# A change to a kernel

A Trainium2 kernel in raw Bass. Each change is traced through the code before it is run; then its result is given, and at the end why.

## The kernel

This version passes the check below. Parts that the changes do not touch are left out, as marked.

~~~python
from contextlib import ExitStack
import concourse.bass as bass
from concourse import mybir
F32 = mybir.dt.float32
F16 = mybir.dt.float16
I32 = mybir.dt.int32
I16 = mybir.dt.int16
U32 = mybir.dt.uint32
ALU = mybir.AluOpType
ACT = mybir.ActivationFunctionType
AX_X = mybir.AxisListType.X
P = 128
EPS = 1e-5
SQUARES = 10
# ... lines 15 to 20 stand in the diff
ALL_ONE = dict(allow_small_or_imprecise_dtypes=True)
class Count:
    def __init__(self):
        self.n = 0
    def up(self, by=1):
        self.n += by
        return self.n
def gnn_moe_kernel(nc, x, x_cols, x_cols_last, src, dst, w_root, w_neigh, b_gnn, rw1, rb1, rw2, rb2,
                   ew1, eb1, ew2, eb2, ew3, eb3, out):
    N, D = x.shape
    E = src.shape[0]
    NE, _, HID = ew1.shape
    RH = rw1.shape[1]
    KD = D // P
    KH = HID // P
# ... lines 36 to 46 left out
    RT = P // R8
    GG = -(-((TH * P + 2 * NB * (R8 - 1)) // R8) // P)
    HI = GG * R8
    UNIT, UNITS = 2, 4
    assert UNIT * UNITS == RT and UNIT == 2
    NT = ((E + NB * (R8 - 1)) // R8 + NB * (UNIT - 1) + RT - UNIT) // RT
    MIX = NB
    PER = (NT - MIX) // MIX
    STEP_ROWS, STEP_COLS = MIX + 1, PER + UNITS
    order = [t for q in range(MIX) for t in (*range(NT - 1 - PER * q, NT - 1 - PER * (q + 1), -1), q)]
# ... lines 57 to 61 left out
    steps = [(g, t, u) for g, t in enumerate(order) for u in (range(UNITS) if t < MIX else (None,))]
    NSTEP = len(steps)
# ... lines 64 to 66 left out
    W1 = D + 2
    W2 = 2 * D
# ... lines 69 to 74 left out
    SLOTS = 24
    RING = (16, 12)
    BT = 13
    BY_BN, XSET = 25, 4
# ... lines 79 to 86 left out
    HR, XS = 1, 3
    YB, YG, XR = 4, 6, 4
    SPREAD = 64
    IN_PASS, PIECE = 10, 8
# ... lines 91 to 93 left out
    with ExitStack() as ctx:
        def sb(name, shape, dt=F32):
            return ctx.enter_context(nc.sbuf_tensor(name, shape, dt))
        def sem(name):
            return ctx.enter_context(nc.semaphore(name))
# ... lines 99 to 147 left out
        rows1 = arena[:, 0:SLOTS * W1].rearrange("p (r w) -> p r w", w=W1)
# ... lines 149 to 156 left out
        ident = sb("ident", [P, P])
        below = sb("below", [P, P])
        ones = sb("ones", [P, P])
# ... lines 160 to 168 left out
        stats = sb("stats", [P, NB, 6])
# ... lines 170 to 190 left out
        banks = ctx.enter_context(nc.psum_tensor("ps", [P, 8 * 512], F32))
        ps = [banks[:, i * 512:(i + 1) * 512] for i in range(8)]
# ... lines 193 to 241 left out
        groups = [range(g, min(g + GROUP, NB)) for g in range(0, NB, GROUP)]
# ... lines 243 to 255 left out
        REC = W12 + KH * D + D
# ... lines 257 to 277 left out
        r1 = carve(KD, RH)
        r2 = carve(NE)
        NBR = 2 * NE * KH + 1
        bias_rows = carve(P)[0:NBR, :]
        row_b2 = carve(NE)[0:1, :]
        wide_b2 = carve(NE)
        bias_cols = carve(NBR)
        br1 = bias_cols[:, 2 * NE * KH:NBR]
# ... lines 286 to 323 left out
        h_again = late[:, 0:HR * GROUP * D].rearrange("p (r b d) -> p r b d", r=HR, b=GROUP)
        row_b3 = late[0:1, GROUP * D + D:GROUP * D + D + NE * D]
        rh = late[:, HR * GROUP * D:HR * GROUP * D + GROUP * P]
        x1 = by_block[:, :, 0:D]
        xn = by_block[:, :, D:W2]
# ... lines 329 to 367 left out
        s_v = sem("vector_step")
# ... lines 369 to 399 left out
        s_row = [sem(f"row_in_{i}") for i in range(max(RING))]
        s_hot = [sem(f"edge_hot_made_{i}") for i in (1, 2)]
        s_sum = [sem(f"tile_summed_{i}") for i in (1, 2)]
        s_add = [sem(f"tile_added_{i}") for i in (1, 2)]
# ... lines 404 to 410 left out
        s_hin = [sem(f"h_again_{i}") for i in range(HR)]
        s_xin = [sem(f"x_again_{i}") for i in range(XS)]
        s_u = sem("half_product")
# ... lines 414 to 416 left out
        s_stat = sem("x1_stats_made")
        s_rw = sem("router_weights_in")
        s_ew = sem("expert_weights_in")
        s_bT = sem("biases_turned")
        s_pad = sem("route_constants_set")
        s_even = sem("half_width_tables_made")
        s_b3 = sem("last_bias_spread_by_pe")
        s_b3a = sem("last_bias_kept")
# ... lines 425 to 431 left out
        s_rha = sem("router_hidden_made")
        s_lg = sem("logits_summed")
        s_lga = sem("logits_made")
# ... lines 435 to 471 left out
        def sp_edges(e):
# ... lines 473 to 502 left out
            e.dma_start(acc[:, NB * W2 - over:NB * W2], local[:, 0:over]).then_inc(s_cleared, 16)
        def sp_x_rows(e, i):
            blocks, at_ = x_sets[i], i % 3 * XSET
# ... lines 506 to 601 left out
        def pe_edges(e):
# ... lines 603 to 650 left out
            e.matmul(ps[7][:, 0:NB2], ones[0:NB2, :], ends_t[0:NB2, :], start=True, stop=True).then_inc(s_unit_sum, 1)
# ... lines 652 to 680 left out
        def pe_centre(e, k):
# ... lines 682 to 685 left out
            out_ = ps[k].rearrange("p (m n) -> p m n", m=2)
# ... lines 687 to 709 left out
        def act_edges(e):
            for i in range(2):
                e.wait_ge(s_bkt_t, i + 1)
                e.activation(bucket_t[0:TC, i * 512:(i + 1) * 512], ps[i][0:TC, :], ACT.Copy).then_inc(s_bkt_c, 1)
# ... lines 714 to 716 left out
            for b in range(NB):
# ... lines 718 to 722 left out
                if not by_pool(b):
# ... lines 724 to 726 left out
                    e.activation(aside[made % 2], bucket_h, ACT.Abs, bias=minus[:, b:b + 1]).then_inc(s_aside, 1)
# ... lines 728 to 730 left out
                    e.activation(mask[b % MR], aside[made % 2], ACT.Relu, bias=ones[:, 0:1], scale=-1.0).then_inc(s_maska, 1)
# ... lines 732 to 748 left out
        def act_stats(e, i):
# ... lines 750 to 752 left out
            for b in blocks:
                row = x_rows[:, x_slot[b], :]
                e.activation(row, row, ACT.Copy, accum_out=stats[:, b, 0:1]).then_inc(s_asum, 1)
            sums = (i - bn_sets) * (XSET + 1) + XSET
            e.wait_ge(s_asum, sums)
            e.activation(mv[:, b0:b0 + n, 0], stats[:, b0:b0 + n, 0], ACT.Copy, scale=-1.0 / D).then_inc(s_asum, 1)
            e.wait_ge(s_asum, sums + 1)
            for b in blocks:
                row = x_rows[:, x_slot[b], :]
                e.activation(row, row, ACT.Square, bias=mv[:, b, 0:1], accum_out=stats[:, b, 1:2]).then_inc(s_asq, 1)
        def act_centred(e):
            e.wait_ge(s_unit_sum, 2)
            for k in range(KD):
                e.activation(both[:, :, k, :], ps[k].rearrange("p (m n) -> p m n", m=2), ACT.Copy).then_inc(s_wca, 1)
        def act_z(e, b):
# ... lines 768 to 772 left out
            e.activation(z_rows[:, b % ZR, :], ps[2 + b % 2][:, 0:D], ACT.Copy, scale=rstd[:, b:b + 1]).then_inc(s_z, 1)
        def z_written(i):
            return s_zout[i % 2], 16 * (i // 2 + 1)
        def act_low(e, c):
# ... lines 777 to 779 left out
            e.activation(lowpart[:, c % 2, :], ps[4 + c % 2][:, HI:2 * HI], ACT.Copy).then_inc(s_lowp, 1)
        def dve_edges(e):
# ... lines 782 to 902 left out
            e.tensor_scalar(ends_t[0:NB2, :], ident[0:NB2, 0:NB2], end_of, None, ALU.mult).then_inc(s_jump, 1)
# ... lines 904 to 906 left out
            for k in range(TW // BT):
# ... lines 908 to 919 left out
                for i, part, u in ((0, high, BY_ACT), (1, low, 0)):
                    e.tensor_tensor(paired(hot_col[:, r, u:BT, i, :]), paired(is_col[:, r, u:BT, :]),
                                    across(part, t0 + u, BT - u, HI), ALU.mult).then_inc(s_hcold, 1)
# ... lines 923 to 936 left out
        def dve_segments(e):
# ... lines 938 to 952 left out
            e.tensor_scalar(seg_i[:, :], seg[:, :], float(NB - 1), float(W2), ALU.min, ALU.mult).then_inc(s_seg, 1)
        def dve_units(e):
# ... lines 955 to 961 left out
            e.tensor_scalar(diag[0:NB2, :], ident[0:NB2, 0:NB2], key[0:NB2, :], None, ALU.mult).then_inc(s_unit, 1)
# ... lines 963 to 975 left out
        def dve_regions(e):
# ... lines 977 to 988 left out
            e.tensor_tensor(is_end[0:NB2, :], ident[0:NB2, NB - 1:NB], ident[0:NB2, NB2 - 1:NB2], ALU.add).then_inc(s_v, 1)
            e.wait_ge(s_v, v.up(5))
            e.tensor_tensor(spare_t[0:NB2, :], spare_t[0:NB2, :], wide(is_end[0:NB2, :]), ALU.mult).then_inc(s_v, 1)
            e.tensor_scalar(to_first, to_first, -float(RT), float(NT * RT), ALU.mult, ALU.add).then_inc(s_v, 1)
# ... lines 993 to 1059 left out
        def sp_list(e, i, a, z):
# ... lines 1061 to 1064 left out
            if z > whole:
                e.dma_start(loaded_tiles[0:rest, i, whole, :], tiles_of[i][whole * P:NT, :]).then_inc(came, 16)
        def dve_rsqrt(e, b0, n, made=s_v):
            var, guess, part = (nsc[:, i, b0:b0 + n] for i in range(3))
# ... lines 1069 to 1072 left out
            for shift_by, factor in ((5.0, 1.0), (0.5625, -0.5 * 0.375 ** 3)):
                e.wait_ge(s_v, v.up())
                e.tensor_tensor(part, guess, guess, ALU.mult).then_inc(s_v, 1)
                e.wait_ge(s_v, v.up())
                e.scalar_tensor_tensor(part, part, factor, var, ALU.mult, ALU.mult).then_inc(s_v, 1)
                if factor == 1.0:
                    e.wait_ge(s_v, v.up())
                    e.scalar_tensor_tensor(part, part, -10.0 / 3.0, part, ALU.add, ALU.mult).then_inc(s_v, 1)
                e.wait_ge(s_v, v.up())
                out_ = guess if factor == 1.0 else rstd[:, b0:b0 + n]
                e.scalar_tensor_tensor(out_, part, shift_by, guess, ALU.add, ALU.mult).then_inc(
# ... lines 1084 to 1086 left out
        def dve_stat(e, b):
            if b % XSET == 0:
                e.wait_ge(*x_rows_in(b // XSET))
            e.bn_stats(stats[:, b, :], x_rows[:, x_slot[b], :]).then_inc(s_bn, 1)
        def dve_variance(e):
            e.wait_ge(s_bn, BY_BN)
            for b in range(BY_BN):
                e.bn_aggr(mv[:, b, :], stats[:, b, :]).then_inc(s_v, 1)
            e.wait_ge(s_v, v.up(BY_BN))
            e.tensor_scalar(nsc[:, 0, 0:BY_BN], mv[:, 0:BY_BN, 1], EPS, None, ALU.add).then_inc(s_var, 1)
        def dve_nodes(e):
# ... lines 1098 to 1104 left out
            e.memset(rows1[:, :, D:W1], 1.0).then_inc(s_one, 1)
# ... lines 1106 to 1111 left out
        def dve_index(e, a, z):
# ... lines 1113 to 1117 left out
            from_, to_ = (0, whole * P) if a else (whole * P, NT)
            e.wait_ge(s_v, v.n)
            if a:
                e.wait_ge(s_region, 12)
                e.tensor_copy(aside_t, ci[:, 0:MIX]).then_inc(s_v, 1)
# ... lines 1123 to 1125 left out
                e.tensor_tensor(ci[:, 0:MIX], ci[:, 0:MIX], aside_t, ALU.add).then_inc(s_v, 1)
# ... lines 1127 to 1131 left out
            v.up()
        STRIDE, ROOT_AT = 6, 4
        def beside(g):
            b, at_ = divmod(g, STRIDE)
# ... lines 1136 to 1142 stand in the diff
            slot = slot_of(k, i)
            earlier_pass = len(range(slot, NT, RING[0])) if i else 0
            return s_row[slot], 16 * (earlier_pass + k // RING[i] + 1)
        def pool_pass(e, i):
# ... lines 1147 to 1154 left out
            for g, t in enumerate(order):
                slot = slot_of(g, i)
                if g >= RING[i]:
                    e.wait_ge(s_sum[i], first[g - RING[i] + 1])
                if i == 0 and t < whole * P and min(order[0:g]) >= whole * P:
                    e.wait_ge(s_idx, 2)
                row = rows2[:, slot, :] if i else rows1[:, slot, 0:D]
                e.indirect_dma_start(out=row, out_offset=None, in_=table,
                                     in_offset=bass.IndirectOffsetOnAxis(ap=idx[:, t:t + 1], axis=0)
                                     ).then_inc(s_row[slot], 16)
# ... lines 1165 to 1168 left out
        def act_pass_1(e):
            e.wait_ge(s_rP, 1)
            e.activation(bias_all, ps[6][:, 0:D], ACT.Copy).then_inc(s_rA, 1)
            for b in range(NB):
                row = pre[:, b % PR, :]
                e.wait_ge(s_pre, b + 1)
                e.activation(row, row, ACT.Relu).then_inc(s_h, 1)
                e.wait_ge(s_h, b + 1)
                e.activation(by_block[:, b, 0:D], row, ACT.Copy, scale=deg[:, b:b + 1]).then_inc(s_half, 1)
        def act_pass_2(e):
            for g in range(NT):
                slot, sq = slot_of(g, 1), RING[1] + g % SQUARES
                e.wait_ge(*landed(g, 1))
                if g >= SQUARES:
                    e.wait_ge(s_sum[1], first[g - SQUARES + 1])
                e.activation(rows2[:, sq, :], rows2[:, slot, :], ACT.Square).then_inc(s_sq, 1)
                if g == SPREAD:
                    act_spread(e)
# ... lines 1187 to 1200 stand in the diff
                    moving = rows2[part, slot:sq + 1:sq - slot, :]
                    out_ = out_.rearrange("p (a w) -> p a w", a=2)
                e.matmul(out_, hot[part, g % HOTS, :], moving, start=True, stop=True).then_inc(s_sum[i], 1)
                if s + 1 == first[g + 1]:
                    if i and g == SPREAD:
                        pe_spread(e)
                    if i:
                        for stage in beside_pe.get(g, ()):
# ... lines 1209 to 1211 left out
        def dve_places(a):
            z = min(NSTEP, a + OFFS)
            _, places = nc.values_load_multi_w_load_instructions(
                offs[0:1, a:z], engines=[mybir.EngineType.DVE], min_val=0, max_val=(NB - 1) * W2,
# ... lines 1216 to 1228 stand in the diff
                    for stage in h_at.get(s, ()):
                        dve_h(e, *stage)
# ... lines 1231 to 1237 stand in the diff
                    g, t, _ = steps[s]
                    if i:
                        e.wait_ge(s_sq, g + 1)
                    else:
                        e.wait_ge(*landed(g, 0))
                    e.tensor_scalar(hot[:, g % HOTS, :], iota[:, :], local[:, t:t + 1], None,
                                    ALU.is_equal).then_inc(s_hot[i], 1)
                if a >= 0:
# ... lines 1246 to 1252 stand in the diff
                e.matmul(ps[6][:, 0:D], ones[0:1, :], bg[:, :], start=True, stop=True).then_inc(s_rP, 1)
            if b >= 2:
                e.wait_ge(s_rA, b)
# ... lines 1256 to 1264 left out
        position = {t: g for g, t in enumerate(order)}
        most_whole = (E + (NB - 1) * (R8 - 1)) // P
        def complete_at(r):
            if r == NB - 1:
                return NT - 1
            whole_tiles = range(NT - (r + 1) * most_whole // (NB - 1), NT)
            return max(position[t] for t in (*whole_tiles, *range(r + 1)))
# ... lines 1272 to 1285 left out
        def dve_h(e, g, stage, r=None):
            b0, z = groups[g][0], groups[g][-1] + 1
            if stage == "degree":
                e.wait_ge(s_add[0], first[complete_at(z - 1) + 1])
                e.tensor_copy(deg[:, b0:z], by_block[:, b0:z, D]).then_inc(s_v, 1)
                v.up()
            elif stage == "divisor":
                e.wait_ge(s_v, v.n)
                e.tensor_scalar(rden[:, b0:z], deg[:, b0:z], 1.0, None, ALU.max).then_inc(s_v, 1)
                e.memset(by_block[:, b0:z, D:W1], 0.0).then_inc(s_v, 1)
# ... lines 1296 to 1301 left out
            else:
                if r == b0:
# ... lines 1304 to 1307 left out
                    if g >= 2:
                        e.wait_ge(s_hout[g % 2], h_written(g - 2))
                        e.wait_ge(s_half, groups[g - 2][-1] + 1)
# ... lines 1311 to 1319 left out
        def sp_block(r):
            return nc.values_load(perm[0:1, r:r + 1], engines=[mybir.EngineType.SP], min_val=0,
                                  max_val=(NB - (1 if r == NB - 1 else 2)) * D,
                                  skip_runtime_bounds_check_because="the last block has the last rank")
# ... lines 1324 to 1330 left out
        def half_of(g):
            return range(-(-len(groups[g]) // 2))
        def pair_of(g, h):
# ... lines 1334 to 1382 stand in the diff
                ticks.setdefault(t, []).append(stage)
            def x1_slowly(pair, t):
                for g in pair:
                    put(t, "x1", g)
                    for h in half_of(g):
# ... lines 1388 to 1393 stand in the diff
                    span_no[g] = len(span_of)
                span_of[pair[0]] = (groups[pair[0]][0], sum(len(groups[g]) for g in pair))
                put(t, "route", pair[0], 0)
                put(t, "route", pair[0], 1)
                t += 1
                for g in pair:
                    for h in half_of(g):
                        put(t, "norm", g, h)
                        put(t + 2, "flip", g, h)
                        t += 1
                    for step in (3, 4, 5):
                        put(t + step - 1, "route", g, step)
                    put(t + 5, "best", g)
                return t + 6
# ... lines 1408 to 1415 stand in the diff
                    put(t + 1, "lanes", s, q)
                    put(t + 2, "places", s, q)
                    t += 2
                put(t + 1, "sort", s, 12)
                return t + 2
            def gates_of(s, t):
                for i, step in enumerate((13, 14, 15)):
                    put(t + i, "sort", s, step)
                return t + 3
            t = gates_of(0, 2)
            t = x1_slowly([IN_PASS + 1], t)
            t = route_slowly([IN_PASS, IN_PASS + 1], t)
            t = x1_slowly([IN_PASS + 2], t)
            t = route_slowly([IN_PASS + 2], t)
            t = sort_slowly(1, t)
            assert t <= tile0[1] - AHEAD, (t, tile0[1])
# ... lines 1432 to 1488 left out
        def sp_records(e):
# ... lines 1490 to 1493 left out
            e.dma_start(bias_rows[0:NE * KH, :], eb1.rearrange("e (k p) -> (e k) p", p=P)).then_inc(s_rw, 16)
            e.dma_start(bias_rows[NE * KH:2 * NE * KH, :], eb2.rearrange("e (k p) -> (e k) p", p=P)).then_inc(s_rw, 16)
            e.dma_start(bias_rows[2 * NE * KH:NBR, :], rb1.rearrange("(a n) -> a n", a=1)).then_inc(s_rw, 16)
            e.dma_start(row_b2, rb2.rearrange("(a n) -> a n", a=1)).then_inc(s_rw, 16)
            e.dma_start(r1, rw1.rearrange("(k p) n -> p k n", p=P)).then_inc(s_rw, 16)
# ... lines 1499 to 1504 left out
            e.wait_ge(s_b3, 1 + NE)
# ... lines 1506 to 1512 left out
        def sp_h_again(e, g):
            b0, n = groups[g][0], len(groups[g])
            if g >= HR:
                e.wait_ge(s_u, g - HR + 1)
            for j in range(n):
                e.dma_start(h_again[:, g % HR, j, :], rows_of(h_table, sp_block(b0 + j))).then_inc(s_hin[g % HR], 16)
        def x_in(g):
            return s_xin[g % XS], 16 * sum(len(groups[k]) for k in range(g % XS, g + 1, XS))
        def h_in(g):
            return s_hin[g % HR], 16 * sum(len(groups[k]) for k in range(g % HR, g + 1, HR))
        def sp_x_again(e, g):
# ... lines 1524 to 1527 left out
            if g < NG - 1:
                for r in groups[g]:
                    e.dma_start(xn[:, r, :], rows_of(x, sp_block(r))).then_inc(s_xin[g % XS], 16)
            else:
                e.wait_ge(s_vv, NG + 1)
                e.dma_start(xn[0:LAST, b0, :], x[b0 * P:N, :]).then_inc(s_xin[g % XS], 16)
# ... lines 1534 to 1551 left out
        def sp_xn(e, g):
            b0, n = groups[g][0], len(groups[g])
            e.wait_ge(s_xn2, b0 + n)
            e.dma_start(xn_table[b0 * P:(b0 + n) * P, :].rearrange("(b p) d -> p b d", p=P),
                        xn[:, b0:b0 + n, :]).then_inc(s_xnout2[g % 2], 16)
# ... lines 1557 to 1559 left out
        def sp_store(e, b0, b1):
            for r in range(b0, b1):
                if r < NB - 1:
                    e.dma_start(rows_of(out, sp_block(r)), x1[:, r, :]).then_inc(s_out, 16)
                else:
                    e.dma_start(out[r * P:N, :], x1[0:LAST, r, :]).then_inc(s_out, 16)
# ... lines 1566 to 1590 left out
        def pool_fetch(e, k):
# ... lines 1592 to 1598 left out
            else:
                e.wait_ge(s_rh, IN_PASS)
# ... lines 1601 to 1617 left out
        def dve_last(e):
            e.wait_ge(s_add[1], NSTEP)
            place_of = {}
            for stage, n, *step in plan:
                dve_stage(e, stage, n, *step)
                if stage == "weights":
# ... lines 1624 to 1627 left out
                    if n == 0:
                        e.wait_ge(s_b3a, 4 + NE)
# ... lines 1630 to 1632 left out
                elif stage == "lift":
                    b, i = dense_tiles[n % DENSE * NE + n // DENSE]
                    e.wait_ge(s_v, v.n)
                    at_ = i * REC + W12 + KH * D
# ... lines 1637 to 1640 left out
                elif stage == "finish" and n >= XT:
# ... lines 1642 to 1646 left out
                    e.scalar_tensor_tensor(x1[:, b, :], ps[3][:, 0:D], dense_gate[:, b - NB + DENSE, i:i + 1],
                                           x1[:, b, :], ALU.mult, ALU.add).then_inc(s_y, 1)
# ... lines 1649 to 1657 left out
                elif stage == "back":
                    e.wait_ge(s_back[n % (YG // 2)], 16 * (n // (YG // 2) + 1))
                    for c in range(2):
                        i = 2 * n + c
                        if i:
                            e.wait_ge(s_acc, i)
                        e.scalar_tensor_tensor(x1[:, n, :], y_in[:, i % YG, :], gate[:, c, n:n + 1], x1[:, n, :],
# ... lines 1665 to 1671 stand in the diff
                dve_route(e, n, step[0])
            elif stage == "best":
                dve_best(e, n)
            elif stage == "sort":
                dve_sort(e, n, step[0])
            elif stage == "tiles":
# ... lines 1678 to 1688 stand in the diff
                e.wait_ge(s_vv, NG)
                e.memset(q_part, 0.0).then_inc(s_vv, 1)
        def dve_x1(e, g):
            b0, n = groups[g][0], len(groups[g])
# ... lines 1693 to 1701 stand in the diff
                if step == 0:
                    e.wait_ge(s_stat, b0 + n)
                    for b in range(b0, b0 + n):
                        e.bn_aggr(mv[:, b, :], stats[:, b, :]).then_inc(s_v, 1)
# ... lines 1706 to 1712 left out
            if step == 5:
                b0, n = groups[g][0], len(groups[g])
                e.wait_ge(s_lg, g + 1)
                if g == 0:
                    e.wait_ge(s_pad, 2)
                    e.wait_ge(s_b3a, 4 + NE)
                e.tensor_tensor(logits[:, b0:b0 + n, 0:NE],
                                ps[6][:, 0:n * TOP_PAD].rearrange("p (i m) -> p i m", m=TOP_PAD)[:, :, 0:NE],
                                wide_b2.unsqueeze(1).to_broadcast([P, n, NE]), ALU.add).then_inc(s_lga, 1)
        def dve_best(e, g):
            b0, n = groups[g][0], len(groups[g])
            e.wait_ge(s_lga, g + 1)
# ... lines 1725 to 1734 left out
        def dve_sort(e, s, step):
# ... lines 1736 to 1744 left out
            prev, own, tiles, upto_t, first_t, off = (ex[:, i, :] for i in range(6))
# ... lines 1746 to 1786 left out
            elif step == 5:
# ... lines 1788 to 1796 left out
                e.tensor_copy(tiles, ex_i).then_inc(s_v, 1)
                e.wait_ge(s_v, v.up())
                e.tensor_tensor_scan(upto_t, tiles, tiles, 0.0, ALU.add, ALU.bypass).then_inc(s_v, 1)
                e.wait_ge(s_v, v.up())
                e.tensor_tensor(first_t, upto_t, tiles, ALU.subtract).then_inc(s_v, 1)
# ... lines 1802 to 1804 left out
            elif step == 6:
                e.tensor_tensor(plc, cum_, tot, ALU.subtract).then_inc(s_v, 1)
                e.wait_ge(s_v, v.up())
                e.tensor_tensor(plc, plc, off.unsqueeze(2).to_broadcast(by_expert), ALU.add).then_inc(s_v, 1)
# ... lines 1809 to 1814 stand in the diff
                for c in range(2):
                    e.tensor_reduce(spot[:, c, 0:n], is_[c].rearrange("p a b -> p b a"), AX_X, ALU.add).then_inc(s_v, 1)
                e.wait_ge(s_v, v.up(2))
            elif step == 7:
# ... lines 1819 to 1821 left out
                e.wait_ge(s_v, v.up())
                e.tensor_copy(lane_of_two[:, :, 0:n, :], parts.unsqueeze(3).to_broadcast([P, 2, n, 2])).then_inc(s_v, 1)
                e.wait_ge(s_v, v.up())
# ... lines 1825 to 1834 stand in the diff
                                ALU.mult).then_inc(s_rec, 1)
            elif step == 12:
                e.wait_ge(s_tokp, piece0[s] + pieces[s])
# ... lines 1838 to 1856 left out
        def dve_tiles(e, s, q):
# ... lines 1858 to 1869 left out
            e.tensor_scalar(lanes, blocks_, lane_no, None, ALU.mult).then_inc(s_v, 1)
# ... lines 1871 to 1882 left out
        def dve_dense_gates(e):
            shape = [P, DENSE, NE]
            for c, out_ in enumerate((dense_gate, dense_part)):
                e.tensor_tensor(out_, iota[:, 0:NE].unsqueeze(1).to_broadcast(shape),
                                chosen[:, c, NB - DENSE:NB].unsqueeze(2).to_broadcast(shape), ALU.is_equal).then_inc(s_v, 1)
            e.wait_ge(s_v, v.up(2))
            for c, out_ in enumerate((dense_gate, dense_part)):
                e.tensor_tensor(out_, out_, gate[:, c, NB - DENSE:NB].unsqueeze(2).to_broadcast(shape),
                                ALU.mult).then_inc(s_v, 1)
            e.wait_ge(s_v, v.up(2))
            e.tensor_tensor(dense_gate, dense_gate, dense_part, ALU.add).then_inc(s_v, 1)
            e.wait_ge(s_v, v.up())
        def flipped(g):
            return xnT_pass if g < IN_PASS else xnT_last
        def act_stage(e, stage, n, *step):
            if stage == "tanh":
                e.wait_ge(s_vv, n + 1)
                for b in pair_of(n, step[0]):
                    e.activation(x1[:, b, :], x1[:, b, :], ACT.Tanh, scale=rden[:, b:b + 1]).then_inc(s_tanh, 1)
            elif stage == "norm":
                e.wait_ge(s_shift, span_no[n] + 1)
                for b in pair_of(n, step[0]):
                    e.activation(xn[:, b, :], x1[:, b, :], ACT.Identity, bias=shift[:, b:b + 1],
                                 scale=rstd[:, b:b + 1]).then_inc(s_xn2, 1)
            elif stage == "flip":
                m = len(pair_of(n, step[0]))
                if n and n != IN_PASS:
# ... lines 1910 to 1916 stand in the diff
        def act_last(e):
            for stage, n, *step in plan:
                act_stage(e, stage, n, *step)
                if stage == "sort" and step[0] == 13:
# ... lines 1921 to 1925 left out
                elif stage == "sort" and step[0] == 14:
# ... lines 1927 to 1929 left out
                elif stage == "turn":
# ... lines 1931 to 1933 left out
                    e.activation(xT[:, n % 2, :], ps[0][:, 0:D], ACT.Copy).then_inc(s_moved, 1)
                elif stage == "layer1":
# ... lines 1936 to 1941 left out
                    for m in range(KH):
                        r = e.activation(h1[:, n % 2, m * P:(m + 1) * P], ps[1][:, m * P:(m + 1) * P], ACT.Relu,
                                         bias=weights_of(n, W12 - 2 * KH + m, 1))
                    r.then_inc(s_h1, 1)
                elif stage == "layer2":
# ... lines 1947 to 1949 left out
                    for m in range(KH):
                        r = e.activation(h2[:, n % 2, m * P:(m + 1) * P], ps[2][:, m * P:(m + 1) * P], ACT.Relu,
                                         bias=weights_of(n, W12 - KH + m, 1))
                    r.then_inc(s_h2, 1)
        def act_spread(e):
            e.activation(iota_e[:, :], iota[:, :], ACT.Copy).then_inc(s_even, 1)
            for c in range(2):
# ... lines 1957 to 1970 stand in the diff
        def act_route(e, g, step):
            blocks = groups[g]
            n = len(blocks)
            if step == 3:
# ... lines 1975 to 1981 stand in the diff
            elif stage == "route":
                pe_route(e, n, step[0])
            elif stage == "sums":
                pe_sums(e, n)
            elif stage == "places":
                pe_places(e, n, step[0])
        def pe_last(e):
            e.wait_ge(s_add[1], NSTEP)
            for stage, n, *step in plan:
                pe_stage(e, stage, n, *step)
                if stage == "turn":
# ... lines 1993 to 1995 left out
                    for j in range(KD):
                        m = e.transpose(ps[0][:, j * P:(j + 1) * P], xg[:, n % XR, j * P:(j + 1) * P], ident[:, :])
                    m.then_inc(s_turn, 1)
                elif stage == "layer1":
                    if n < XT:
                        e.wait_ge(s_moved, n + 1)
                        e.wait_ge(s_wcopy, n + 1)
                        moving = xT[:, n % 2, :]
                    else:
                        b = dense_tiles[n - XT][0]
                        e.wait_ge(s_xnM, moves[NG])
                        moving = flipped(b // GROUP)[:, b % GROUP, :, :].rearrange("p k m -> p (k m)")
                    if n:
                        e.wait_ge(s_h1, n)
                    pe_layer(e, n, ps[1], 0, moving).then_inc(s_l1, 1)
# ... lines 2011 to 2015 left out
                elif stage == "layer3":
# ... lines 2017 to 2027 left out
                    for j in range(KH):
                        m = e.matmul(ps[3][:, 0:D], h2[:, n % 2, j * P:(j + 1) * P], last_of[j],
                                     start=(j == 0), stop=(j == KH - 1))
# ... lines 2031 to 2042 stand in the diff
            for m in range(KH):
                for j in range(KD):
                    at_ = left_at + j * HID + m * P
                    t = e.matmul(bank[:, m * P:(m + 1) * P], weights_of(k, at_, P), moving[:, j * P:(j + 1) * P],
                                 start=(j == 0), stop=(j == KD - 1))
            return t
        def pe_flip(e, g, h):
            if (g, h) == (0, 0):
# ... lines 2051 to 2061 stand in the diff
            if step == 3:
                e.wait_ge(s_xnM, moves[g + 1])
# ... lines 2064 to 2070 stand in the diff
                e.wait_ge(s_rha, g + 1)
                if g:
                    e.wait_ge(s_lga, g)
                for i in range(n):
                    at_ = i * TOP_PAD
                    m = e.matmul(ps[6][:, at_:at_ + NE], rh[:, i * P:(i + 1) * P], r2, start=True, stop=True)
                m.then_inc(s_lg, 1)
        def pe_sums(e, s):
# ... lines 2079 to 2083 left out
            e.matmul(ps[7][:, 256:256 + NE * n], ones[:, :], member[:, 0:NE * n], start=True,
# ... lines 2085 to 2092 left out
        block = ctx.enter_context(nc.Block())
# ... lines 2094 to 2130 left out
def kernel(**inputs):
# ... lines 2132 to 2141 left out
    for name in _INS:
        a = np.ascontiguousarray(inputs[name])
        arrays[f"in_{name}"] = a
        args.append(nc.dram_tensor(f"in_{name}", a.shape, mybir.dt.from_np(a.dtype), kind="ExternalInput").ap())
    args.append(nc.dram_tensor("result", arrays["in_x"].shape, F32, kind="ExternalOutput").ap())
# ... lines 2147 to 2149 left out
~~~

## The check

Each version is built for the chip and then run in the instruction-level simulator with its race detector on. The run must end, and the outputs must be finite and agree with the reference within bounds. A version can fail by a data race, a semaphore race, a deadlock, NaN or inf, wrong values, a read of memory that it has not written, or a refusal by the build. The simulator fills memory that was never written with NaN and refuses most reads of bytes that still belong to an earlier tile.

## Change 1, to the kernel above

~~~diff
--- before.py
+++ after.py
@@ -15,6 +15,7 @@
 HOTS = 6
 BANKS = 4
 LAG = 3
+BANKS_2, LAG_2 = 6, 5
 OFFS = 8
 TOP_PAD = 8
 GROUP = 4
@@ -1136,7 +1137,7 @@
             return b if at_ == ROOT_AT and b < NB else None
         kept_at = {first[g + 1] + LAG + 1: beside(g) for g in range(NT) if beside(g) is not None}
         assert max(kept_at) < NSTEP
-        assert RING[1] + SQUARES <= SLOTS and BANKS == LAG + 1 <= HOTS
+        assert RING[1] + SQUARES <= SLOTS and BANKS == LAG + 1 <= HOTS and BANKS_2 == LAG_2 + 1 <= HOTS
         def slot_of(k, i):
             return k % RING[i]
         def landed(k, i):
@@ -1187,14 +1188,14 @@
                 for stage in beside_act.get(g, ()):
                     act_stage(e, *stage)
         def pe_pass(e, i):
-            width = (W1, W2)[i]
+            width, n_banks = (W1, W2)[i], (BANKS, BANKS_2)[i]
             for s, (g, t, u) in enumerate(steps):
                 slot, sq = slot_of(g, i), RING[1] + g % SQUARES
                 part = slice(0, P) if u is None else slice(u * P // UNITS, (u + 1) * P // UNITS)
-                moving, out_ = rows1[part, slot, :], ps[s % BANKS][:, 0:width]
+                moving, out_ = rows1[part, slot, :], ps[s % n_banks][:, 0:width]
                 if u:
-                    if s >= BANKS:
-                        e.wait_ge(s_add[i], s - BANKS + 1)
+                    if s >= n_banks:
+                        e.wait_ge(s_add[i], s - n_banks + 1)
                 else:
                     e.wait_ge(s_hot[i], g + 1)
                 if i:
@@ -1216,13 +1217,13 @@
                 skip_runtime_bounds_check_because="the block's number was limited to NB - 1")
             return dict(zip(range(a, z), places))
         def dve_pass(e, i):
-            width = (W1, W2)[i]
+            width, n_banks, lag = (W1, W2)[i], (BANKS, BANKS_2)[i], (LAG, LAG_2)[i]
             if i:
                 e.wait_ge(s_half, NB)
             else:
                 e.wait_ge(s_offs, 32)
             place = dve_places(0)
-            for s in range(NSTEP + LAG):
+            for s in range(NSTEP + lag):
                 if i == 0 and s in kept_at:
                     dve_root(e, kept_at[s])
                 if i == 0:
@@ -1231,7 +1232,7 @@
                 elif s < NSTEP and not steps[s][2]:
                     for stage in beside_dve.get(steps[s][0], ()):
                         dve_stage(e, *stage)
-                a = s - LAG
+                a = s - lag
                 if a >= 0 and a % OFFS == 0 and a + OFFS < NSTEP:
                     place.update(dve_places(a + OFFS))
                 if s < NSTEP and not steps[s][2]:
@@ -1246,7 +1247,7 @@
                     if a:
                         e.wait_ge(s_add[i], a)
                     block = acc[:, bass.ds(place.pop(a), width)]
-                    e.tensor_tensor(block, ps[a % BANKS][:, 0:width], block, ALU.add)._wait_ge(
+                    e.tensor_tensor(block, ps[a % n_banks][:, 0:width], block, ALU.add)._wait_ge(
                         s_sum[i], a + 1).then_inc(s_add[i], 1)
         def pe_root(e, b):
             if b == 0:
@@ -1334,49 +1335,55 @@
             return groups[g][2 * h:2 * h + 2]
         beside_dve, beside_act, beside_pe = {}, {}, {}
         def plan_second_pass():
+            taken_by_dve = set()
             def put(engine, g, *stage):
-                if g < NT:
-                    engine.setdefault(g, []).append(stage)
+                assert g < NT
+                engine.setdefault(g, []).append(stage)
+                return g
+            def put_dve(g, *stage):
+                while g in taken_by_dve or order[g] < MIX or order[g - 1] < MIX:
+                    g += 1
+                taken_by_dve.add(g)
+                return put(beside_dve, g, *stage)
             for g in range(IN_PASS + 1):
-                t = complete_at(groups[g][-1]) + LAG + 2
-                put(beside_dve, t, "x1", g)
+                t = put_dve(complete_at(groups[g][-1]) + LAG_2 + 2, "x1", g, 0)
+                t = put_dve(t + 1, "x1", g, 1)
                 put(beside_act, t + 13, "tanh", g, 0)
-                put(beside_act, t + 15, "tanh", g, 1)
-                put(beside_dve, t + 18, "x2", g)
-                assert t + 18 < NT
+                put(beside_act, t + 14, "tanh", g, 1)
+                t = put_dve(t + 16, "x2", g)
                 if g == IN_PASS:
+                    for j in range(len(groups[g])):
+                        t = put_dve(t + 1, "stats", g, j)
                     break
                 span_no[g], span_of[g] = g, (groups[g][0], len(groups[g]))
-                put(beside_dve, t + 21, "route", g, 0)
-                put(beside_dve, t + 22, "route", g, 1)
-                put(beside_act, t + 35, "norm", g, 0)
-                put(beside_act, t + 36, "norm", g, 1)
-                put(beside_pe, t + 37, "flip", g, 0)
-                put(beside_act, t + 50, "flip", g, 0)
-                put(beside_pe, t + 51, "flip", g, 1)
-                put(beside_act, t + 64, "flip", g, 1)
-                put(beside_pe, t + 65, "route", g, 3)
-                put(beside_act, t + 78, "route", g, 3)
-                put(beside_pe, t + 79, "route", g, 4)
-                put(beside_dve, t + 86, "route", g, 5)
-                put(beside_dve, t + 87, "best", g)
-                assert t + 87 < NT, (g, t)
+                for j in range(len(groups[g])):
+                    t = put_dve(t + 1, "stats", g, j)
+                t = put_dve(t + 1, "route", g, 0)
+                t = put_dve(t + 1, "route", g, 1)
+                t = put(beside_act, t + 12, "norm", g, 0)
+                t = put(beside_act, t + 1, "norm", g, 1)
+                t = put(beside_pe, t + 1, "flip", g, 0)
+                t = put(beside_act, t + 11, "flip", g, 0)
+                t = put(beside_pe, t + 1, "flip", g, 1)
+                t = put(beside_act, t + 11, "flip", g, 1)
+                t = put(beside_pe, t + 1, "route", g, 3)
+                t = put(beside_act, t + 11, "route", g, 3)
+                t = put(beside_pe, t + 1, "route", g, 4)
+                t = put_dve(t + LAG_2 + 2, "route", g, 5)
+                t = put_dve(t + 1, "best", g)
                 if g == cut[1] - 1:
-                    sorted_at = t + 88
-            t = sorted_at
-            put(beside_dve, t, "sort", 0, 2)
-            put(beside_pe, t + 1, "sums", 0)
-            for i, step in enumerate((4, 5, 6, 7)):
-                put(beside_dve, t + 7 + 2 * i, "sort", 0, step)
-            t += 16
+                    sorted_at = t + 1
+            t = put_dve(sorted_at, "sort", 0, 2)
+            t = put(beside_pe, t + 1, "sums", 0)
+            t += LAG_2 + 1
+            for step in (4, 5, 6, 61, 7, 71):
+                t = put_dve(t + 1, "sort", 0, step)
             assert position[NT - PIECE * CTE] < t and position[NT - PIECE * P // 2] < t
             for q in range(pieces[0]):
-                put(beside_dve, t, "tiles", 0, q)
-                put(beside_dve, t + 1, "lanes", 0, q)
-                put(beside_pe, t + 2, "places", 0, q)
-                t += 7
-            put(beside_dve, t, "sort", 0, 12)
-            assert t < NT
+                t = put_dve(t + 1, "tiles", 0, q)
+                t = put_dve(t + 1, "lanes", 0, q)
+                t = put(beside_pe, t + 1, "places", 0, q) + LAG_2 + 1
+            t = put_dve(t + 1, "sort", 0, 12)
         def side_work():
             ticks = {}
             def put(t, *stage):
@@ -1388,6 +1395,8 @@
                         t += 1
                         put(t, "tanh", g, h)
                     put(t + 2, "x2", g)
+                    for j in range(len(groups[g])):
+                        put(t + 2, "stats", g, j)
                 return t + 3
             def route_slowly(pair, t):
                 for g in pair:
@@ -1408,8 +1417,9 @@
             def sort_slowly(s, t):
                 put(t, "sort", s, 2)
                 put(t + 1, "sums", s)
-                for i, step in enumerate((4, 5, 6, 7)):
-                    put(t + 2 + i, "sort", s, step)
+                for i, steps in enumerate(((4,), (5,), (6, 61), (7, 71))):
+                    for step in steps:
+                        put(t + 2 + i, "sort", s, step)
                 t += 6
                 for q in range(pieces[s]):
                     put(t, "tiles", s, q)
@@ -1665,7 +1675,10 @@
                                                ALU.mult, ALU.add).then_inc(s_acc, 1)
         def dve_stage(e, stage, n, *step):
             if stage == "x1":
-                dve_variation(e, n)
+                for part in step or range(2):
+                    dve_variation(e, n, part)
+            elif stage == "stats":
+                dve_x1_stats(e, n, step[0])
             elif stage == "x2":
                 dve_x1(e, n)
             elif stage == "route":
@@ -1678,11 +1691,13 @@
                 dve_tiles(e, n, step[0])
             elif stage == "lanes":
                 dve_lanes(e, n, step[0])
-        def dve_variation(e, g):
+        def dve_variation(e, g, part):
             b0, n = groups[g][0], len(groups[g])
             s_part, q_part = (by_block[:, b0:b0 + n, i * D:(i + 1) * D] for i in range(2))
-            e.wait_ge(*h_in(g))
-            e.tensor_tensor(s_part, s_part, h_again[:, g % HR, 0:n, :], ALU.mult).then_inc(s_u, 1)
+            if part == 0:
+                e.wait_ge(*h_in(g))
+                e.tensor_tensor(s_part, s_part, h_again[:, g % HR, 0:n, :], ALU.mult).then_inc(s_u, 1)
+                return
             e.wait_ge(s_u, g + 1)
             e.scalar_tensor_tensor(s_part, s_part, -2.0, q_part, ALU.mult, ALU.add).then_inc(s_vv, 1)
             if g == NG - 1:
@@ -1693,9 +1708,10 @@
             e.wait_ge(s_tanh, b0 + n)
             e.wait_ge(*x_in(g))
             e.tensor_tensor(x1[:, b0:b0 + n, :], x1[:, b0:b0 + n, :], xn[:, b0:b0 + n, :], ALU.add).then_inc(s_x1, 1)
+        def dve_x1_stats(e, g, j):
+            b = groups[g][j]
             e.wait_ge(s_x1, g + 1)
-            for b in groups[g]:
-                e.bn_stats(stats[:, b, :], x1[:, b, :]).then_inc(s_stat, 1)
+            e.bn_stats(stats[:, b, :], x1[:, b, :]).then_inc(s_stat, 1)
         def dve_route(e, g, step):
             if g in span_of:
                 b0, n = span_of[g]
@@ -1809,6 +1825,7 @@
                 e.wait_ge(s_v, v.up())
                 e.tensor_tensor(place[:, 0:NE * n], place[:, 0:NE * n], ps[7][:, 0:NE * n], ALU.add).then_inc(s_v, 1)
                 e.wait_ge(s_v, v.up())
+            elif step == 61:
                 for c in range(2):
                     e.tensor_tensor(is_[c], is_[c], plc, ALU.mult).then_inc(s_v, 1)
                 e.wait_ge(s_v, v.up(2))
@@ -1825,10 +1842,12 @@
                 e.tensor_scalar(parts, spots, 7, None, ALU.logical_shift_right).then_inc(s_v, 1)
                 e.wait_ge(s_v, v.up())
                 e.tensor_copy(tile_of_two[:, :, 0:n, :], parts.unsqueeze(3).to_broadcast([P, 2, n, 2])).then_inc(s_v, 1)
+                e.wait_ge(s_v, v.up())
+            elif step == 71:
                 e.tensor_tensor(past[:, 0:nt, :], iota[:, 0:nt].unsqueeze(2).to_broadcast([P, nt, NE - 1]),
                                 upto_t[:, 0:NE - 1].unsqueeze(1).to_broadcast([P, nt, NE - 1]),
                                 ALU.is_ge).then_inc(s_v, 1)
-                e.wait_ge(s_v, v.up(2))
+                e.wait_ge(s_v, v.up())
                 e.tensor_reduce(cumul[:, 0:nt], past[:, 0:nt, :], AX_X, ALU.add).then_inc(s_v, 1)
                 e.wait_ge(s_v, v.up())
                 e.tensor_scalar(rec_at[:, tile0[s]:tile0[s] + nt], cumul[:, 0:nt], float(REC), None,
@@ -1910,7 +1929,7 @@
                     e.wait_ge(s_rh, n)
                 e.wait_ge(s_xnT, moves[n] + step[0] + 1)
                 j = 2 * step[0]
-                e.activation(flipped(n)[:, j:j + m, :, :].rearrange("p b k m -> p (b k m)"), ps[4][:, 0:m * D],
+                e.activation(flipped(n)[:, j:j + m, :, :].rearrange("p b k m -> p (b k m)"), ps[6][:, 0:m * D],
                              ACT.Copy).then_inc(s_xnM, 1)
             elif stage == "route":
                 act_route(e, n, step[0])
@@ -1957,14 +1976,14 @@
                 e.activation(block_two[:, c, :, :], iota[:, 0:NB].unsqueeze(2).to_broadcast([P, NB, 2]),
                              ACT.Copy, bias=float((2 + c) * BLOCKS2)).then_inc(s_even, 1)
             e.wait_ge(s_bT, 1)
-            e.activation(bias_cols, ps[5][:, 0:NBR], ACT.Copy).then_inc(s_b3a, 1)
+            e.activation(bias_cols, ps[6][:, 0:NBR], ACT.Copy).then_inc(s_b3a, 1)
             e.wait_ge(s_b3a, 1)
             for i in range(2):
                 e.activation(records[:, :, W12 - 2 * KH + i * KH:W12 - KH + i * KH],
                              bias_cols[:, i * NE * KH:(i + 1) * NE * KH].rearrange("p (e k) -> p e k", e=NE),
                              ACT.Copy).then_inc(s_b3a, 1)
             e.wait_ge(s_b3, 1)
-            e.activation(wide_b2, ps[4][:, 0:NE], ACT.Copy).then_inc(s_b3a, 1)
+            e.activation(wide_b2, ps[7][:, 0:NE], ACT.Copy).then_inc(s_b3a, 1)
             for i in range(NE):
                 e.wait_ge(s_b3, i + 2)
                 e.activation(records[:, i, W12 + KH * D:REC], ps[6 + i % 2][:, 0:D], ACT.Copy).then_inc(s_b3a, 1)
@@ -1975,7 +1994,7 @@
                 e.wait_ge(s_rh, g + 1)
                 if g:
                     e.wait_ge(s_lg, g)
-                e.activation(rh[:, 0:n * P], ps[5][:, 0:n * P], ACT.Relu, bias=br1).then_inc(s_rha, 1)
+                e.activation(rh[:, 0:n * P], ps[6][:, 0:n * P], ACT.Relu, bias=br1).then_inc(s_rha, 1)
         def pe_stage(e, stage, n, *step):
             if stage == "flip":
                 pe_flip(e, n, step[0])
@@ -2031,12 +2050,11 @@
                     m.then_inc(s_l3, 1)
         def pe_spread(e):
             e.wait_ge(s_rw, 96)
-            e.transpose(ps[5][:, 0:NBR], bias_rows, ident[0:NBR, 0:NBR]).then_inc(s_bT, 1)
-            e.matmul(ps[4][:, 0:NE], ones[0:1, :], row_b2, start=True, stop=True).then_inc(s_b3, 1)
+            e.transpose(ps[6][:, 0:NBR], bias_rows, ident[0:NBR, 0:NBR]).then_inc(s_bT, 1)
+            e.matmul(ps[7][:, 0:NE], ones[0:1, :], row_b2, start=True, stop=True).then_inc(s_b3, 1)
             e.wait_ge(s_ew, N_EW)
             for i in range(NE):
-                if i >= 2:
-                    e.wait_ge(s_b3a, 4 + i - 1)
+                e.wait_ge(s_b3a, 1 if i == 0 else 4 + i - 1)
                 e.matmul(ps[6 + i % 2][:, 0:D], ones[0:1, :], row_b3[:, i * D:(i + 1) * D], start=True,
                          stop=True).then_inc(s_b3, 1)
         def pe_layer(e, k, bank, left_at, moving):
@@ -2051,11 +2069,13 @@
                 e.wait_ge(s_b3a, 4 + NE)
             else:
                 e.wait_ge(s_xnM, moves[g] + h)
+            if g and h == 0:
+                e.wait_ge(s_lga, g)
             for i, b in enumerate(pair_of(g, h)):
                 e.wait_ge(s_xn2, b + 1)
                 for k in range(KD):
                     at_ = (i * KD + k) * P
-                    m = e.transpose(ps[4][:, at_:at_ + P], xn[:, b, k * P:(k + 1) * P], ident[:, :])
+                    m = e.transpose(ps[6][:, at_:at_ + P], xn[:, b, k * P:(k + 1) * P], ident[:, :])
             m.then_inc(s_xnT, 1)
         def pe_route(e, g, step):
             n = len(groups[g])
@@ -2064,7 +2084,7 @@
                 if g:
                     e.wait_ge(s_rha, g)
                 for k in range(KD):
-                    m = e.matmul(ps[5][:, 0:n * P], r1[:, k, :], flipped(g)[:, 0:n, k, :], start=(k == 0),
+                    m = e.matmul(ps[6][:, 0:n * P], r1[:, k, :], flipped(g)[:, 0:n, k, :], start=(k == 0),
                                  stop=(k == KD - 1))
                 m.then_inc(s_rh, 1)
             elif step == 4:
~~~

### Trace

**Step 1. The hunks, in order.**
- Constants: `BANKS_2, LAG_2 = 6, 5`; the assert now also covers them against `HOTS` = 6.
- `pe_pass` and `dve_pass`: pass 2 uses banks 0 to 5 with lag 5; pass 1 keeps 4 banks and lag 3. Semaphores `s_add`, `s_hot`, `s_sum`.
- `plan_second_pass`: `put_dve` gives DVE stages free positions; the stages are split ("x1" parts 0/1, "stats", 61, 71).
- `side_work`: "stats" added after "x2"; sort steps 61 and 71 added. `route_slowly` is not altered.
- `dve_stage`, `dve_variation`, `dve_x1_stats`, `dve_sort`: split bodies on `s_u`, `s_vv`, `s_x1`, `s_stat`, `s_v`.
- ACT flip reads `ps[6]` instead of `ps[4]`. `act_spread` reads `ps[6]` and `ps[7]`. ACT route 3 reads `ps[6]` instead of `ps[5]`.
- `pe_spread` writes `ps[6]`, `ps[7]`, and its waits on `s_b3a` change.
- `pe_flip` writes `ps[6]` and gains `if g and h == 0: e.wait_ge(s_lga, g)`. `pe_route` step 3 writes `ps[6]`.

**Step 2. Six banks and lag 5.** Does PE overwrite a bank still being read? For `u` truthy the wait is `s_add[i] >= s - n_banks + 1`. At s = 17 that is 12, so the add of step 11 is complete; at s = 97 it is 92, the add of step 91, which used the same bank (91 % 6 = 1 = 97 % 6). For other steps the wait is `s_hot[i] >= g + 1`. DVE makes that hot at trip s. At trip s - 1 it issued add s - 6, which waited on `s_sum >= s - 5`. The add therefore sits ahead of the hot write on a strict FIFO queue, and the page on VectorE says that the next op does not start until the pipe empties unless it is not held. An exact ordering claim is thin here, but the same distance, banks = lag + 1, holds in both passes. The tail runs to `NSTEP + 5`, so the last add is a = NSTEP - 1. The suspicion is not followed to a failure.

**Step 3. Start of pass 2 on banks 4 and 5.** Steps 4 and 5 may write them without an `s_add` wait. What pass 1 did there is in left-out lines of `pe_root`. DVE begins pass 2 with `e.wait_ge(s_half, NB)`; `s_half` follows `s_h` and `s_pre` for every block, and the hots come after that wait, so all of pass 1's blocks are finished before PE's first hot.

**Step 4. `pe_spread` and `act_spread`.** PE writes `ps[6]` (transpose, `s_bT`) and `ps[7]` (`s_b3` = 1). For i = 0 it waits `s_b3a >= 1`, the copy of `bias_cols` out of `ps[6]`. For i = 1 it waits 4: one `bias_cols`, two record copies, one `wide_b2`, so `ps[7]` has been read. For i = 2 it waits 5, the read of `ps[6]` for i = 0. ACT meets `s_bT` and `s_b3` in the order PE gives them. This closes by counting.

**Step 5. DVE splits.** Step 61 follows step 6, whose last wait drains `s_v`. Step 7 now ends in `v.up()` after one copy and step 71 waits one after `past`; before, two increments met one `v.up(2)`. The counts agree. "x1" part 0 increments `s_u`, and part 1 waits `s_u >= g + 1`. "stats" waits `s_x1 >= g + 1`. In `side_work`, "x1" with no part runs `range(2)`, since `step` is empty. These close.

**Step 6. `ps[6]` as a shared bank.** Flip, route 3 and route 4 (logits) now share it, with their readers. Within one group the chain is flip h0, ACT copy (`s_xnM`), flip h1, ACT copy, route 3 (waits `s_xnM >= moves[g + 1]`), ACT Relu (`s_rha`), route 4 (waits `s_rha >= g + 1`), DVE step 5 (`s_lga`). The next group's flip waits `s_lga >= g`, which means that all logits of groups 0 to g - 1 have been read. As protection this is right, provided that PE issues route 4 of group g - 1 before the flip of group g. Does every plan issue them so?

**Step 7. The late plan by hand.** `side_work` calls `route_slowly([IN_PASS, IN_PASS + 1], t)`, that is, groups 10 and 11 together. Let T be t after the two "route" puts and `t += 1`, with two halves in each group.
- Group 10: `put(t, "norm", g, h)` and `put(t + 2, "flip", g, h)` give norm at T and T+1, flip at T+2 and T+3; t becomes T+2. `put(t + step - 1, "route", g, step)` gives route 3 at T+4, route 4 at T+5, route 5 at T+6.
- Group 11: norm at T+2 and T+3, flip h0 at T+4, flip h1 at T+5; route 3 at T+6.

The PE stages in tick order are: flip(10,0), flip(10,1), then at T+4 route(10,3) and flip(11,0), then at T+5 route(10,4) and flip(11,1). So flip(11,0) stands one tick before route(10,4). With a single half in each group the flip falls at T+3 and route 4 at T+4, so the order is the same.

**Step 8. What flip(11,0) waits for.** `g` = 11 and `h` = 0, so `e.wait_ge(s_lga, 11)`. `s_lga` is incremented once per group by DVE in `dve_route` step 5. Groups 0 to 9 give 10 (they are planned in pass 2). The eleventh is group 10's, guarded by `e.wait_ge(s_lg, g + 1)` = 11. `s_lg` is incremented for group 10 only by `m.then_inc(s_lg, 1)` in `pe_route` step 4. That instruction is issued by the same `pe_last` loop, `for stage, n, *step in plan: pe_stage(...)`, after flip(11,0). PE's wait holds back its own later instructions; the Trainium skill's page on TensorE allows only LDWEIGHTS to be pulled ahead, while MATMULs stay in program order. So PE waits for DVE, DVE for route(10,4), and route(10,4) stands behind PE's wait.

**Step 9. Can the left-out lines break the cycle?** The flattening of `ticks` into `plan` is not printed. The two stages lie in different ticks, so only a reordering of ticks could help, and nothing printed does that. Before the change flip(11,0) waited only on `s_xnM` and `s_xn2`, using `ps[4]` while logits used `ps[6]`, so the overlap of two groups was harmless then.

**Step 10. In-pass plan.** There, positions are per group, and the flip of g + 1 must likewise come after route 4 of g. Whether the spacing by `complete_at` is long enough depends on left-out sizes; if it is too short the same cycle comes sooner. The `assert g < NT` and the index `order[g]` cannot be evaluated without NT.

**Step 11. Weighing.** The cycle of step 8 does not depend on timing: it stands in program order. A build refusal through `assert g < NT` is possible but not shown. The forecast is a deadlock in the late side work, PE on `s_lga >= 11`.

Verdict before the run: it deadlocks (chance of passing: 5 in 100).

### Result

The version deadlocked.

~~~text
DeadlockException: Deadlock detected!
simulate(): machine quiescent with 6 timeline(s) still parked — deadlock:
  Core 0: PE waits for DVE, DVE waits for PE.
  Core 0: PE is stuck at I-9177 (EventSemaphore, just before kernel.py:2078): logits_made (Sem223) is 10 and must be >= 11. DVE I-34980 (TensorTensor, kernel.py:1735) would add 1, but comes 12 instructions after I-34942, where DVE is stuck; 2 more instructions would add to it.
  Core 0: DVE is stuck at I-34942 (EventSemaphore, just before kernel.py:1666): layer_3_summed (Sem243) is 16 and must be >= 17. PE I-9219 (Matmult, kernel.py:2048) would add 1, but comes 23 instructions after I-9177, where PE is stuck; 95 more instructions would add to it.
  Core 0: ACT is stuck at I-41322 (Activation, kernel.py:1932): route_xn_turned (Sem216) is 22 and must be >= 23. PE I-9182 (Matmult, kernel.py:2078) would add 1, but comes 4 instructions after I-9177, where PE is stuck; 2 more instructions would add to it.
  Core 0: PL is stuck at I-49657 (RegisterMove, just before kernel.py:1616): y_made (Sem244) is 16 and must be >= 17. DVE I-34943 (TensorTensor, kernel.py:1666) would add 1, but comes 2 instructions after I-34942, where DVE is stuck; 95 more instructions would add to it.
  Core 0: SP is stuck at I-1450 (EventSemaphore, just before kernel.py:1543): variation_summed (Sem202) is 12 and must be >= 13. DVE I-35090 (TensorScalarPtr, kernel.py:1702) would add 1, but comes 61 instructions after I-34942, where DVE is stuck; 1 more instruction would add to it.
~~~

## Trying a fix

Steps 7 and 8 found it: PE's I-9177 holds `logits_made` at 10, needing 11; DVE, whose I-34980 would add it, already parks on `layer_3_summed` (16, needing 17). Overlapped late groups need separate banks; `ps[4]`, `ps[5]` are free after pass 2, and no tick moves.

~~~diff
--- before.py
+++ after.py
@@ -1930,5 +1930,6 @@
                 e.wait_ge(s_xnT, moves[n] + step[0] + 1)
                 j = 2 * step[0]
-                e.activation(flipped(n)[:, j:j + m, :, :].rearrange("p b k m -> p (b k m)"), ps[6][:, 0:m * D],
+                e.activation(flipped(n)[:, j:j + m, :, :].rearrange("p b k m -> p (b k m)"),
+                             ps[6 if n < IN_PASS else 4][:, 0:m * D],
                              ACT.Copy).then_inc(s_xnM, 1)
             elif stage == "route":
@@ -1995,5 +1996,6 @@
                 if g:
                     e.wait_ge(s_lg, g)
-                e.activation(rh[:, 0:n * P], ps[6][:, 0:n * P], ACT.Relu, bias=br1).then_inc(s_rha, 1)
+                e.activation(rh[:, 0:n * P], ps[6 if g < IN_PASS else 5][:, 0:n * P], ACT.Relu,
+                             bias=br1).then_inc(s_rha, 1)
         def pe_stage(e, stage, n, *step):
             if stage == "flip":
@@ -2070,5 +2072,5 @@
             else:
                 e.wait_ge(s_xnM, moves[g] + h)
-            if g and h == 0:
+            if 0 < g < IN_PASS and h == 0:
                 e.wait_ge(s_lga, g)
             for i, b in enumerate(pair_of(g, h)):
@@ -2076,5 +2078,6 @@
                 for k in range(KD):
                     at_ = (i * KD + k) * P
-                    m = e.transpose(ps[6][:, at_:at_ + P], xn[:, b, k * P:(k + 1) * P], ident[:, :])
+                    m = e.transpose(ps[6 if g < IN_PASS else 4][:, at_:at_ + P], xn[:, b, k * P:(k + 1) * P],
+                                    ident[:, :])
             m.then_inc(s_xnT, 1)
         def pe_route(e, g, step):
@@ -2085,5 +2088,6 @@
                     e.wait_ge(s_rha, g)
                 for k in range(KD):
-                    m = e.matmul(ps[6][:, 0:n * P], r1[:, k, :], flipped(g)[:, 0:n, k, :], start=(k == 0),
+                    m = e.matmul(ps[6 if g < IN_PASS else 5][:, 0:n * P], r1[:, k, :],
+                                 flipped(g)[:, 0:n, k, :], start=(k == 0),
                                  stop=(k == KD - 1))
                 m.then_inc(s_rh, 1)
~~~

Groups from 10 on get `ps[4]` for flips and `ps[5]` for route 3, as before the change, so the late flip needs no logits wait. `pe_last` first waits for `s_add[1]` to reach `NSTEP`, so pass 2 has released both banks. The `s_xnM`, `s_rha` and `s_lga` waits guard reuse. The remaining risk is a fault later in the late phase that the deadlock hid, such as a wrong value or race from the split stages. Chance of passing: 88 in 100.

The patched version passed the check.

The run confirms that separate late banks end the deadlock and that no second fault lay behind it in the simulator; the patched version was not run on a chip. The patch cures the fault: the wait goes from group 10 on because the shared bank goes too. It gives up `ps[6]` for late flips and route 3; pass 2 keeps six banks. No hunk was tested alone. That no left-out late stage uses `ps[4]` or `ps[5]` cannot be read from the printed lines; the run found no conflict there. Separate banks are not the only way: an order that puts all that the awaited increment needs from PE ahead of the wait would also end this cycle, and was not tried.

## Why change 1 failed

The rule comes from the code and the message: a queue's wait holds everything behind it, so a needed increment must not stand behind a wait that depends on it. Before the change, flips and route 3 had banks apart from the logits, so the flip needed no such wait.

A chip would hang as well (not run): the waits are real semaphores, and the skill page on TensorE keeps MATMULs in program order.

The trace in hindsight. Steps 7 and 8 decided it; their tick order and the needed count hold.

Step 8's edge "DVE for route(10,4)" is a dependency that the code has, but it is not where DVE parked in the run. DVE stopped earlier, on `layer_3_summed`, and the `s_lg` wait stands behind that one. The PE matmul that would add to `layer_3_summed`, I-9219, also stands behind I-9177. The head of the cycle and its cause are the same.

Step 10's doubt is settled: the program built, so `assert g < NT` held, and `logits_made` reached 10, so the in-pass groups got their logits. Step 3 leaned on left-out `pe_root` lines, and step 9 on the unprinted flattening of `ticks`. The message does not show where route(10,4) stands in PE's queue; it shows the layer-3 matmul that DVE needs behind the same wait. Step 2 left the hot-after-add order open; the patched version keeps six banks and lag 5 and passed, so the check found no fault there.

To carry over. When a change adds a wait, as this bank merge did, check every plan that issues the stages, including those that overlap two groups. Whatever the waiting queue supplies to the awaited increment, and to all that the other engine must first pass, has to be issued ahead of the wait.
